# A change to a kernel

A Trainium2 kernel in Tile. Each change is traced through the code before it is run; then its result is given, and at the end why.

## The reference

~~~python
import numpy as np
import jax
import jax.numpy as jnp
def _softmax(x, axis=-1):
    return jax.nn.softmax(x, axis=axis)
def _gelu(x):
    return jax.nn.gelu(x, approximate=True)
def _silu(x):
    return jax.nn.silu(x)
def _sigmoid(x):
    return jax.nn.sigmoid(x)
def _layernorm(x, axis=-1, eps=1e-05):
    m = jnp.mean(x, axis=axis, keepdims=True)
    v = jnp.var(x, axis=axis, keepdims=True)
    return (x - m) / jnp.sqrt(v + eps)
def _scatter_add(tgt, idx, src, axis=0):
    return tgt.at[idx].add(src)
def _segment_sum(src, seg, n):
    return jax.ops.segment_sum(src, seg, n)
kernel_name = 'mk_flamingo_gated_d1_seqx_r4_0f3247'
def setup_inputs(seed: int=0):
    np.random.seed(seed)
    _w = jnp.asarray
    def _rec_inputs():
        import jax
        import jax.numpy as jnp
        _rk = jax.random.key(seed)
        x = -0.0003929 + 0.9999 * jax.random.normal(jax.random.fold_in(_rk, 1), (16, 112, 256), jnp.float32)
        _lenS = 112 - jax.random.randint(jax.random.fold_in(_rk, 7), (16,), 0, max(1, 112 // 4) + 1, jnp.int32)
        _lenS2 = 375 - jax.random.randint(jax.random.fold_in(_rk, 8), (16,), 0, max(1, 375 // 4) + 1, jnp.int32)
        _ctx_768P = jax.random.normal(jax.random.fold_in(_rk, 11), (16, 16, 192), jnp.float32)
        _ctx_768c = jax.random.dirichlet(jax.random.fold_in(_rk, 511), 0.3 * jnp.ones((16,), jnp.float32), (16, 375))
        _ctx_768t = jnp.einsum('bsk,bkd->bsd', _ctx_768c, _ctx_768P)
        _ctx_768t = _ctx_768t * jax.lax.rsqrt(jnp.mean(jnp.square(_ctx_768t)) + 1e-12) * 0.953939
        ctx_768 = 0.00095986 + 0.999812 * (_ctx_768t + 0.3 * jax.random.normal(jax.random.fold_in(_rk, 611), (16, 375, 192), jnp.float32))
        _validS = jnp.arange(112)[None, :] < _lenS[:, None]
        _validS2 = jnp.arange(375)[None, :] < _lenS2[:, None]
        _causal = jnp.tril(jnp.ones((112, 112), dtype=bool))
        mask_BxS2_bf1 = jnp.ones((16, 375), dtype=bool)
        _g = jax.random.normal(jax.random.fold_in(_rk, 9001), (2, 1), jnp.float32)
        _g = jnp.sign(_g) * jnp.maximum(jnp.abs(_g), 1.0) + (_g == 0) * 1.0
        g_xattn = _g[0]
        g_ffn = _g[1]
        return (x, ctx_768, mask_BxS2_bf1, g_xattn, g_ffn)
    x, ctx_768, mask_BxS2_bf1, g_xattn, g_ffn = _rec_inputs()
    def _L0_xattn_setup():
        import jax, jax.numpy as jnp
        import numpy as np
        DIM = 256
        CTX_DIM = 192
        HEADS = 16
        key = jax.random.key(seed)
        ks = jax.random.split(key, 7)
        B, N, M = (4, 1024, 64)
        x = jax.random.normal(ks[0], (B, N, DIM), dtype=jnp.float32)
        context = jax.random.normal(ks[1], (B, M, CTX_DIM), dtype=jnp.float32)
        context_mask = jnp.ones((B, M), dtype=bool)
        s_d = 1.0 / np.sqrt(DIM)
        s_c = 1.0 / np.sqrt(CTX_DIM)
        Wq = jax.random.normal(ks[2], (DIM, DIM), dtype=jnp.float32) * s_d
        Wk = jax.random.normal(ks[3], (CTX_DIM, DIM), dtype=jnp.float32) * s_c
        Wv = jax.random.normal(ks[4], (CTX_DIM, DIM), dtype=jnp.float32) * s_c
        Wo = jax.random.normal(ks[5], (DIM, DIM), dtype=jnp.float32) * s_d
        return {'x': x, 'context': context, 'context_mask': context_mask, 'Wq': Wq, 'Wk': Wk, 'Wv': Wv, 'Wo': Wo}
    _L0_xattn_all = _L0_xattn_setup()
    _L0_xattn_in = {k: v for k, v in _L0_xattn_all.items() if k in ('Wq', 'Wk', 'Wv', 'Wo')}
    del _L0_xattn_all
    def _L0_ffn_setup():
        import jax, jax.numpy as jnp
        import numpy as np
        D_MODEL, D_FF, N_EXPERTS, TOP_K = (256, 512, 8, 2)
        B, S = (2, 512)
        key = jax.random.key(seed)
        ks = jax.random.split(key, 6)
        sd = 1.0 / np.sqrt(D_MODEL)
        sf = 1.0 / np.sqrt(D_FF)
        return {'x': jax.random.normal(ks[0], (B, S, D_MODEL), jnp.float32), 'router_w': jax.random.normal(ks[1], (N_EXPERTS, D_MODEL), jnp.float32) * sd, 'gate_w': jax.random.normal(ks[2], (N_EXPERTS, D_MODEL, D_FF), jnp.float32) * sd, 'gate_b': jnp.zeros((N_EXPERTS, D_FF), jnp.float32), 'up_w': jax.random.normal(ks[3], (N_EXPERTS, D_MODEL, D_FF), jnp.float32) * sd, 'up_b': jnp.zeros((N_EXPERTS, D_FF), jnp.float32), 'down_w': jax.random.normal(ks[4], (N_EXPERTS, D_FF, D_MODEL), jnp.float32) * sf, 'down_b': jnp.zeros((N_EXPERTS, D_MODEL), jnp.float32)}
    _L0_ffn_all = _L0_ffn_setup()
    _L0_ffn_in = {k: v for k, v in _L0_ffn_all.items() if k in ('router_w', 'gate_w', 'gate_b', 'up_w', 'up_b', 'down_w', 'down_b')}
    del _L0_ffn_all
    return {'x': x, 'ctx_768': ctx_768, 'mask_BxS2_bf1': mask_BxS2_bf1, 'g_xattn': g_xattn, 'g_ffn': g_ffn, 'L0_xattn_Wq': _L0_xattn_in['Wq'], 'L0_xattn_Wk': _L0_xattn_in['Wk'], 'L0_xattn_Wv': _L0_xattn_in['Wv'], 'L0_xattn_Wo': _L0_xattn_in['Wo'], 'L0_ffn_router_w': _L0_ffn_in['router_w'], 'L0_ffn_gate_w': _L0_ffn_in['gate_w'], 'L0_ffn_gate_b': _L0_ffn_in['gate_b'], 'L0_ffn_up_w': _L0_ffn_in['up_w'], 'L0_ffn_up_b': _L0_ffn_in['up_b'], 'L0_ffn_down_w': _L0_ffn_in['down_w'], 'L0_ffn_down_b': _L0_ffn_in['down_b']}
def reference(x, ctx_768, mask_BxS2_bf1, g_xattn, g_ffn, L0_xattn_Wq, L0_xattn_Wk, L0_xattn_Wv, L0_xattn_Wo, L0_ffn_router_w, L0_ffn_gate_w, L0_ffn_gate_b, L0_ffn_up_w, L0_ffn_up_b, L0_ffn_down_w, L0_ffn_down_b):
    import jax
    import jax.numpy as jnp
    def _L0_xattn_ref(x, context, context_mask, Wq, Wk, Wv, Wo):
        import jax, jax.numpy as jnp
        import numpy as np
        DIM = 256
        CTX_DIM = 192
        HEADS = 16
        B, N, _ = x.shape
        M = context.shape[1]
        hd = DIM // HEADS
        scale = hd ** (-0.5)
        q = (x @ Wq).reshape(B, N, HEADS, hd).transpose(0, 2, 1, 3)
        k = (context @ Wk).reshape(B, M, HEADS, hd).transpose(0, 2, 1, 3)
        v = (context @ Wv).reshape(B, M, HEADS, hd).transpose(0, 2, 1, 3)
        scores = jnp.einsum('bhid,bhjd->bhij', q, k) * scale
        max_neg = -jnp.finfo(scores.dtype).max
        scores = jnp.where(context_mask[:, None, None, :], scores, max_neg)
        attn = jax.nn.softmax(scores, axis=-1)
        out = jnp.einsum('bhij,bhjd->bhid', attn, v)
        out = out.transpose(0, 2, 1, 3).reshape(B, N, DIM)
        return out @ Wo
    def _L0_ffn_ref(x, router_w, gate_w, gate_b, up_w, up_b, down_w, down_b):
        import jax, jax.numpy as jnp
        import numpy as np
        D_MODEL, D_FF, N_EXPERTS, TOP_K = (256, 512, 8, 2)
        B, S = (2, 512)
        b, s, d = x.shape
        xf = x.reshape(b * s, d)
        n = xf.shape[0]
        router_logits = xf @ router_w.T
        probs = jax.nn.softmax(router_logits, axis=-1)
        topv, topi = jax.lax.top_k(probs, TOP_K)
        mask = jnp.zeros_like(probs).at[jnp.arange(n)[:, None], topi].set(1.0)
        probs = probs * mask
        probs = probs / (probs.sum(axis=-1, keepdims=True) + 1e-09)
        g = jnp.einsum('nd,edf->nef', xf, gate_w) + gate_b
        u = jnp.einsum('nd,edf->nef', xf, up_w) + up_b
        h = jax.nn.silu(g) * u
        expert_out = jnp.einsum('nef,efd->ned', h, down_w) + down_b
        y = jnp.einsum('ne,ned->nd', probs, expert_out)
        return y.reshape(b, s, d)
    x = x + jnp.tanh(g_xattn[0]) * _L0_xattn_ref(_layernorm(x, axis=-1), ctx_768, mask_BxS2_bf1, L0_xattn_Wq, L0_xattn_Wk, L0_xattn_Wv, L0_xattn_Wo)
    x = x + jnp.tanh(g_ffn[0]) * _L0_ffn_ref(_layernorm(x, axis=-1), L0_ffn_router_w, L0_ffn_gate_w, L0_ffn_gate_b, L0_ffn_up_w, L0_ffn_up_b, L0_ffn_down_w, L0_ffn_down_b)
    return x
_drawn_inputs = setup_inputs
def setup_inputs(seed=0):
    import zlib
    import numpy as np
    out = dict(_drawn_inputs(seed))
    spreads = {'L0_ffn_gate_b': (0.0, 0.1), 'L0_ffn_up_b': (0.0, 0.1), 'L0_ffn_down_b': (0.0, 0.1)}
    factors = {}
    for name, (base, spread) in spreads.items():
        noise = np.random.default_rng([zlib.crc32(name.encode()), seed]).standard_normal(out[name].shape)
        drawn = base * np.exp(spread * noise) if base else spread * noise
        out[name] = jnp.asarray(drawn.astype(out[name].dtype))
    for name, factor in factors.items():
        out[name] = (out[name] * factor).astype(out[name].dtype)
    return out
~~~

## The kernel

This version passes the check below. Parts that the changes do not touch are left out, as marked.

~~~python
from contextlib import ExitStack
import concourse.bass as bass
import concourse.tile as tile
from concourse import mybir
from concourse.masks import make_identity
from concourse._compat import with_exitstack
F32 = mybir.dt.float32
I32 = mybir.dt.int32
AF = mybir.ActivationFunctionType
ALU = mybir.AluOpType
AX = mybir.AxisListType
PSUM = bass.MemoryType.PSUM
def merge(*lists):
    order = [
        ((i + 0.5) / len(steps), n, i) for n, steps in enumerate(lists) for i in range(len(steps))
    ]
    for _, n, i in sorted(order):
        lists[n][i]()
@with_exitstack
def kernel_body(
    ctx: ExitStack,
    tc: tile.TileContext,
# ... lines 23 to 39 left out
):
    nc = tc.nc
    B, N, D = x.shape
    C, M = ctxT.shape[1], ctxT.shape[2]
    H, HD = 16, 16
    E, _, F = gate_w.shape
    KD = D // 128
    CW = C - 128
    NG = H // 4
    R_MAX, R_MASK = HD, HD + 1
    KC = 125
    NKC = M // KC
    NF = F // 128
    T = B * N
    TOP = 2
    BLK = 128
    CAP = T
    NBLK = TOP * T // BLK + E - 1
    BMAX = CAP // BLK
    FIRST = B - 5
    NA = -(-(TOP * FIRST * N - E * (BLK - 1)) // BLK)
    NB = NBLK - NA
    MAIN = NB - 3
    SURE = -(-(TOP * T - E * (BLK - 1)) // BLK) - NA
    WB = 2 * F + D
    EPS = 1e-5
    BIG = 1e30
    PE, SP = mybir.EngineType.PE, mybir.EngineType.SP
    DVE, ACT = mybir.EngineType.DVE, mybir.EngineType.Activation
    POOL = mybir.EngineType.Pool
    const = ctx.enter_context(tc.tile_pool(name="const", bufs=1))
    small = ctx.enter_context(tc.tile_pool(name="small", bufs=2))
    wpool = ctx.enter_context(tc.tile_pool(name="w", bufs=1))
    dram = ctx.enter_context(tc.tile_pool(name="dram", bufs=1, space=bass.MemoryType.DRAM))
    normed = dram.tile([T, D], F32, name="normed", tag="normed")
    routed = dram.tile([E * CAP, 2], F32, name="routed", tag="routed")
    total = dram.tile([T + BLK, D], F32, name="total", tag="total")
    bias_d = dram.tile([E, WB], F32, name="bias_d", tag="bias_d")
    wg = wpool.tile([128, E, KD, F], F32, name="wg", tag="wg")
    wu = wpool.tile([128, E, KD, F], F32, name="wu", tag="wu")
    wd = wpool.tile([128, E, NF, D], F32, name="wd", tag="wd")
    def load_w(e):
        return [
            lambda: nc.scalar.dma_start(
                out=wg[:, e], in_=gate_w[e].rearrange("(k p) f -> p k f", p=128)
            ),
            lambda: nc.scalar.dma_start(
                out=wu[:, e], in_=up_w[e].rearrange("(k p) f -> p k f", p=128)
            ),
            lambda: nc.scalar.dma_start(
                out=wd[:, e], in_=down_w[e].rearrange("(k p) d -> p k d", p=128)
            ),
        ]
    ident = const.tile([128, 128], F32)
    make_identity(nc, ident)
    mhalf = const.tile([128, 1], F32)
    nc.gpsimd.memset(mhalf, -0.5)
    tiny = const.tile([128, 1], F32)
    nc.gpsimd.memset(tiny, 1e-9)
    rwT = const.tile([128, KD, E], F32)
    ones = const.tile([128, 128], F32)
    nc.gpsimd.memset(ones, 1.0)
    ahead = const.tile([N, N], F32)
    nc.gpsimd.affine_select(
        out=ahead, in_=ones[:N, :N], compare_op=ALU.is_gt, fill=0.0, base=0,
        pattern=[[1, N]], channel_multiplier=-1,
    )
    region = const.tile([128, E], F32)
    for e in range(E):
        nc.gpsimd.memset(region[:, e : e + 1], float(e * CAP))
    number_i = const.tile([N, B], I32)
    nc.gpsimd.iota(number_i, pattern=[[N, B]], base=0, channel_multiplier=1)
    number = const.tile([N, B], F32)
    nc.gpsimd.tensor_copy(number, number_i)
    lane_i = const.tile([128, 1], I32)
    nc.gpsimd.iota(lane_i, pattern=[[0, 1]], base=0, channel_multiplier=1)
    lane = const.tile([128, 1], F32)
    nc.gpsimd.tensor_copy(lane, lane_i)
    index_i = const.tile([128, NBLK], I32)
    nc.gpsimd.iota(index_i, pattern=[[1, NBLK]], base=0, channel_multiplier=0)
    index = const.tile([128, NBLK], F32)
    nc.gpsimd.tensor_copy(index, index_i)
    upto = const.tile([128, E, E], F32)
    nc.gpsimd.affine_select(
        out=upto, in_=ones[:, : E * E].rearrange("p (e i) -> p e i", i=E),
        compare_op=ALU.is_ge, fill=0.0, base=0, pattern=[[1, E], [-1, E]], channel_multiplier=0,
    )
    clear = const.tile([128, D], F32)
    nc.gpsimd.memset(clear, 0.0)
    counts = [const.tile([N, E], F32, name=f"counts{i}") for i in range(2)]
    nc.gpsimd.memset(counts[0], 0.0)
    with tc.tile_pool(name="lconst", bufs=1) as lc, tc.tile_pool(
        name="l2", bufs=2
    ) as l2, tc.tile_pool(name="pt", bufs=3) as ptp, tc.tile_pool(
        name="ps_s", bufs=2, space=PSUM
    ) as ps_s, tc.tile_pool(name="ps_m", bufs=3, space=PSUM) as ps_m, tc.tile_pool(
        name="ps_o", bufs=1, space=PSUM
    ) as ps_o, tc.manual_schedule(engines={PE, SP, DVE, ACT}), ExitStack() as room:
        ac = room.enter_context(tc.tile_pool(name="aconst", bufs=1))
        a2 = room.enter_context(tc.tile_pool(name="a2", bufs=2))
        ctx_tiles, xas, xss = {}, {}, {}
        def load_wide(tile, rows):
            nc.sync.dma_start(out=tile[:, 0, :], in_=rows[:128])
            for i in range(2):
                nc.sync.dma_start(out=tile[i * CW : (i + 1) * CW, 1, :], in_=rows[128:])
        def load_ctx(b):
            c = a2.tile([128, 2, M], F32, name=f"c_{b}", tag="c", bufs=3)
            load_wide(c, ctxT[b])
            ctx_tiles[b] = c
        def load_xa(b, q=nc.sync):
            xas[b] = a2.tile([N, D], F32, name=f"xa_{b}", tag="xa", bufs=3)
            q.dma_start(out=xas[b], in_=x[b])
        def load_xs(b):
            xss[b] = l2.tile([N, D], F32, name=f"xs_{b}", tag="xs", bufs=3)
            nc.sync.dma_start(out=xss[b], in_=x[b])
        mu = ac.tile([B, M], mybir.dt.uint8)
        nc.sync.dma_start(out=mu, in_=mask)
        load_xa(0, nc.scalar)
        load_ctx(0)
        stage_q = ac.tile([128, KD, D], F32, name="stage_q")
        nc.scalar.dma_start(out=stage_q, in_=wq.rearrange("(k p) d -> p k d", p=128))
        wk_sb = ac.tile([128, 2, D], F32)
        load_wide(wk_sb, wk)
        load_xa(1, nc.scalar)
        load_ctx(1)
        wv_sb = ac.tile([128, 2, D], F32)
        load_wide(wv_sb, wv)
        load_xa(2, nc.scalar)
        gates = const.tile([128, 2], F32)
        wo_sb = lc.tile([128, KD, D], F32)
        stage_b = ac.tile([128, 2, E * NF], F32, name="stage_b")
        def load_more():
            nc.sync.dma_start(out=gates[:, 0:1], in_=g_xattn.partition_broadcast(128))
            nc.sync.dma_start(out=gates[:, 1:2], in_=g_ffn.partition_broadcast(128))
            nc.sync.dma_start(out=wo_sb, in_=wo.rearrange("(k p) d -> p k d", p=128))
            nc.sync.dma_start(out=rwT, in_=routerT.rearrange("(k p) e -> p k e", p=128))
            nc.sync.dma_start(out=stage_b[:, 0, :], in_=gate_bT)
            nc.sync.dma_start(out=stage_b[:, 1, :], in_=up_bT)
            nc.sync.dma_start(out=bias_d[:, 2 * F :], in_=down_b)
            nc.sync.dma_start(out=total[T : T + BLK], in_=clear)
            nc.sync.dma_start(
                out=routed.rearrange("(p r) w -> p (r w)", p=128),
                in_=clear[:, : E * CAP * 2 // 128],
            )
        wqp = ac.tile([128, KD * H, 32], F32)
        nc.gpsimd.memset(wqp, 0.0)
        nc.gpsimd.tensor_copy(
            wqp[:, :, 0:HD], stage_q.rearrange("p k (h d) -> p (k h) d", d=HD)
        )
        id4 = ident.rearrange("p (r d) -> p r d", d=32)
        row_max = ac.tile([128, 1], F32)
        nc.vector.reduce_sum(row_max, id4[:, :, R_MAX], axis=AX.X)
        row_mask = ac.tile([128, 1], F32)
        nc.vector.reduce_sum(row_mask, id4[:, :, R_MASK], axis=AX.X)
        k_sb = [
            (lc if i == (B - 1) % 3 else ac).tile([128, NG, M], F32, name=f"k{i}")
            for i in range(3)
        ]
        v_sb = [
            (lc if i == (B - 1) % 2 else ac).tile([KC, NKC, H // 2, 3, HD], F32, name=f"v{i}")
            for i in range(2)
        ]
        mt = ac.tile([N, NG, 4, 32], F32)
        def set_keys(i):
            nc.scalar.copy(
                k_sb[i].rearrange("p g m -> p (g m)"), row_max.to_broadcast([128, NG * M])
            )
        set_keys(0)
        scrap = lc.tile([1, 1], F32)
        iota_e = lc.tile([N, E], F32)
        valid = ac.tile([B, 1], F32)
        nc.vector.reduce_max(valid, mu, axis=AX.X)
        valid_b = ac.tile([B, 128], F32)
        nc.vector.tensor_copy(valid_b, valid.to_broadcast([B, 128]))
        low = ac.tile([B, 1], F32)
        nc.vector.tensor_scalar(low, valid, BIG, None, ALU.mult)
        vps = ps_m.tile([128, 512], F32, name="vps", tag="m")
        nc.tensor.transpose(vps[:, :B], valid_b, ident[:B, :B])
        q_scale = ac.tile([128, B], F32)
        mb = ac.tile([B, M], F32)
        tg = const.tile([128, 2], F32)
        def bias_rows():
            for i in range(2):
                bps = ps_m.tile([128, 512], F32, name=f"bps{i}", tag="m")
                nc.tensor.transpose(bps[: E * NF, :128], stage_b[:, i, :], ident)
                bsb = small.tile([E * NF, 128], F32, name=f"bsb{i}", tag=f"bsb{i}", bufs=1)
                nc.scalar.copy(bsb, bps[: E * NF, :128])
                nc.sync.dma_start(
                    out=bias_d[:, i * F : (i + 1) * F].rearrange("e (k p) -> e k p", p=128),
                    in_=bsb,
                )
        st = [{} for _ in range(B)]
        pairs = [{} for _ in range(B // 2)]
        def apart(ins, b, what):
            if b >= FIRST:
                tc.declare_no_dep(ins.ins, group=what + "_first", reason="rows of others")
                tc.add_to_no_dep_group(what + "_late", ins.ins)
        def first(ins, j, what):
            if j < NA:
                tc.declare_no_dep(ins.ins, group=what + "_late", reason="rows of others")
                tc.add_to_no_dep_group(what + "_first", ins.ins)
        def ln_stats(s, src):
            stats = small.tile([N, nc.vector.BN_STATS_DIM], F32, name="stats", tag="stats")
            nc.vector.bn_stats(stats, src)
            s["mv"] = small.tile([N, nc.vector.BN_AGGR_DIM], F32, name="mv", tag="mv", bufs=4)
            nc.vector.bn_aggr(s["mv"], stats)
            ve = small.tile([N, 1], F32, name="ve", tag="ve")
            nc.vector.tensor_scalar_add(ve, s["mv"][:, 1:2], EPS)
            s["rstd"] = small.tile([N, 1], F32, name="rstd", tag="rstd", bufs=4)
            nc.gpsimd.tensor_tensor(s["rstd"], ve, mhalf[:N], ALU.pow)
        def ln_apply(s, src, dst):
            nc.vector.tensor_scalar(
                dst, src, s["mv"][:, 0:1], s["rstd"], ALU.subtract, ALU.mult
            )
        def norm_a(b):
            ln_stats(st[b], xas[b])
        def norm_b(b):
            st[b]["xn"] = a2.tile([N, D], F32, name=f"xn_{b}", tag="xn")
            ln_apply(st[b], xas[b], st[b]["xn"])
        def turn_x(b):
            pr = pairs[b // 2]
            if b % 2 == 0:
                pr["xnT"] = a2.tile([128, KD, 2, N], F32, name=f"xnT_{b}", tag="xnT")
            ps = ps_m.tile([128, 512], F32, name=f"xt_{b}", tag="m")
            for k in range(KD):
                nc.tensor.transpose(
                    ps[:, k * N : (k + 1) * N],
                    st[b]["xn"][:, k * 128 : (k + 1) * 128],
                    ident[:N, :N],
                )
            nc.scalar.activation(
                pr["xnT"][:, :, b % 2, :],
                ps[:, : KD * N].rearrange("p (k n) -> p k n", n=N),
                AF.Copy,
                scale=q_scale[:, b : b + 1],
            )
        def queries(b):
            pr, u = pairs[b // 2], b % 2
            if u == 0:
                pr["q1"] = a2.tile([128, NG, 2 * N], F32, name=f"q1_{b}", tag="q1")
            ps = ps_m.tile([128, 512], F32, name=f"q_{b}", tag="m")
            for j in range(2):
                g = 2 * u + j
                for k in range(KD):
                    nc.tensor.matmul(
                        ps[:, j * 2 * N : (j + 1) * 2 * N],
                        lhsT=wqp[:, k * H + 4 * g : k * H + 4 * g + 4, :],
                        rhs=pr["xnT"][:, k],
                        start=(k == 0),
                        stop=(k == KD - 1),
                    )
            nc.vector.tensor_scalar(
                pr["q1"][:, 2 * u : 2 * u + 2, :],
                ps[:, : 4 * N].rearrange("p (j n) -> p j n", j=2),
                row_mask,
                None,
                ALU.add,
            )
        def masks(b):
            for r in range(4):
                row = 32 * r + R_MASK
                nc.sync.dma_start(
                    out=k_sb[b % 3][row : row + 1],
                    in_=mb[b : b + 1].unsqueeze(1).to_broadcast([1, NG, M]),
                )
        def keys(b, j):
            c = ctx_tiles[b]
            if j == 0:
                st[b]["kc"] = a2.tile([128, 2, M], F32, name=f"kc_{b}", tag="kc", bufs=1)
            ps = st[b]["kp", j] = ps_m.tile([128, 512], F32, name=f"kp_{b}_{j}", tag="m")
            nc.tensor.matmul(
                ps[:, :M], lhsT=wk_sb[:, 0, j * 128 : (j + 1) * 128], rhs=c[:, 0, :],
                start=True, stop=False,
            )
        def keys_end(b):
            c = ctx_tiles[b]
            for j in range(2):
                rows = slice(j * CW, (j + 1) * CW)
                nc.tensor.matmul(
                    st[b]["kp", j][:, :M],
                    lhsT=wk_sb[rows, 1, j * 128 : (j + 1) * 128],
                    rhs=c[rows, 1, :],
                    start=False, stop=True,
                )
            for j in range(2):
                keys_out(b, j)
        def keys_out(b, j):
            ps = st[b]["kp", j]
            nc.scalar.copy(st[b]["kc"][:, j, :], ps[:, :M])
            if j == 1:
                kt, kc = k_sb[b % 3], st[b]["kc"]
                for r in range(4):
                    for gh in range(2):
                        q = nc.scalar if b == 0 and gh else nc.sync
                        q.dma_start(
                            out=kt[32 * r : 32 * r + HD, gh : NG : 2, :],
                            in_=kc[64 * gh + 16 * r : 64 * gh + 16 * r + HD],
                        )
        def values(b, chunks):
            ct = ctx_tiles[b]
            pss = []
            for c in chunks:
                ps = ps_m.tile([128, 512], F32, name=f"vp_{b}_{c}", tag="m")
                pss.append(ps)
                nc.tensor.matmul(
                    ps[:KC, :D], lhsT=ct[:, 0, c * KC : (c + 1) * KC], rhs=wv_sb[:, 0, :],
                    start=True, stop=False,
                )
            for i, (c, ps) in enumerate(zip(chunks, pss)):
                rows = slice(i * CW, (i + 1) * CW)
                nc.tensor.matmul(
                    ps[:KC, :D],
                    lhsT=ct[rows, 1, c * KC : (c + 1) * KC],
# ... lines 353 to 355 left out
            for c, ps in zip(chunks, pss):
                nc.scalar.copy(
                    v_sb[b % 2][:, c, :, 0:3:2, :],
                    ps[:KC, :D].rearrange("p (h t d) -> p h t d", t=2, d=HD),
                )
        def maxima(b, u):
            g, rp = divmod(u, 2)
            q1, kt = pairs[b // 2]["q1"], k_sb[b % 3]
            ps = ps_s.tile([128, 2, 512], F32, name=f"s_{b}_{u}", tag="s")
            def head(j):
                rows = slice(32 * (2 * rp + j), 32 * (2 * rp + j) + 32)
                nc.tensor.matmul(
                    ps[:N, j, :M],
                    lhsT=q1[rows, g, (b % 2) * N : (b % 2 + 1) * N],
                    rhs=kt[rows, g, :],
                    start=True,
                    stop=True,
                )
            def empty():
                nc.vector.reduce_max(
                    mt[:, g, 2 * rp : 2 * rp + 2, R_MAX], ps[:N, :, :M], axis=AX.X
                )
            return [lambda j=j: head(j) for j in range(2)], empty
        def q_less_max(b):
            ps = ps_m.tile([128, 512], F32, name=f"mt_{b}", tag="m")
            for g in range(NG):
                nc.tensor.transpose(
                    ps[:, g * N : (g + 1) * N],
                    mt[:, g].rearrange("p r d -> p (r d)"),
                    ident[:N, :N],
                )
            st[b]["q2"] = l2.tile([128, NG, N], F32, name=f"q2_{b}", tag="q2")
            nc.vector.tensor_tensor(
                st[b]["q2"],
                pairs[b // 2]["q1"][:, :, (b % 2) * N : (b % 2 + 1) * N],
                ps[:, : NG * N].rearrange("p (g n) -> p g n", n=N),
                ALU.subtract,
            )
        def scores(b, u):
            c, rp = divmod(u, 2)
            q2, kt = st[b]["q2"], k_sb[b % 3]
            ps = ps_s.tile([128, 2, 512], F32, name=f"st_{b}_{u}", tag="s")
            def group(g):
                for j in range(2):
                    rows = slice(32 * (2 * rp + j), 32 * (2 * rp + j) + 32)
                    nc.tensor.matmul(
                        ps[:KC, j, g * N : (g + 1) * N],
                        lhsT=kt[rows, g, c * KC : (c + 1) * KC],
                        rhs=q2[rows, g, :],
                        start=True,
                        stop=True,
                    )
            def empty():
                pt = st[b][u] = ptp.tile([KC, 2, NG * N], F32, name=f"pt_{b}_{u}", tag="pt")
                nc.scalar.activation(pt, ps[:KC, :, : NG * N], AF.Exp)
            return [lambda g=g: group(g) for g in range(NG)], empty
        def both(i, first, second):
            units = [
                what(i + shift, u) for what, shift, u in (first, second) if 0 <= i + shift < B
            ]
            merge(*(steps for steps, _ in units))
            for _, empty in units:
                empty()
        def weighted(b, c):
            if c == 0:
                st[b]["o"] = ps_o.tile([128, 512], F32, name=f"o_{b}", tag="o")
# ... lines 422 to 433 left out
            if c == NKC - 1:
                st[b]["osb"] = l2.tile([128, NG * N], F32, name=f"osb_{b}", tag="osb", bufs=1)
                nc.scalar.copy(st[b]["osb"], o[:, : NG * N])
        def turn_o(b):
            s = st[b]
            ps = ps_m.tile([128, 512], F32, name=f"ot_{b}", tag="m")
# ... lines 440 to 444 left out
            rd = small.tile([N, H // 2, 2], F32, name="rd", tag="rd")
            nc.vector.reciprocal(rd, o4[:, :, 1:3, 0])
            s["on"] = l2.tile([N, H // 2, 2, HD], F32, name=f"on_{b}", tag="on", bufs=1)
# ... lines 448 to 453 left out
        def turn_on(b):
            s = st[b]
            ps = ps_m.tile([128, 512], F32, name=f"ont_{b}", tag="m")
            on = s["on"].rearrange("p h t d -> p (h t d)")
            for k in range(KD):
                nc.tensor.transpose(
                    ps[:, k * N : (k + 1) * N], on[:, k * 128 : (k + 1) * 128], ident[:N, :N]
                )
            s["onT"] = l2.tile([128, KD * N], F32, name=f"onT_{b}", tag="onT", bufs=1)
            nc.scalar.copy(s["onT"], ps[:, : KD * N])
        def project(b):
            s, xb = st[b], xss[b]
            ps = ps_m.tile([128, 512], F32, name=f"pr_{b}", tag="m")
# ... lines 467 to 479 left out
        def norm2(b):
            s = st[b]
            s["row"] = l2.tile([N, D], F32, name=f"row_{b}", tag="row")
            ln_apply(s, xss[b], s["row"])
            nc.sync.dma_start(out=normed[b * N : (b + 1) * N], in_=s["row"])
            s["ent"] = small.tile([N, TOP, 2], F32, name=f"ent_{b}", tag="ent", bufs=3)
            nc.gpsimd.tensor_copy(
                s["ent"][:, :, 0], number[:, b : b + 1].to_broadcast([N, TOP])
            )
        def turn_x2(b):
            s = st[b]
            ps = ps_m.tile([128, 512], F32, name=f"x2t_{b}", tag="m")
            for k in range(KD):
                nc.tensor.transpose(
                    ps[:, k * N : (k + 1) * N],
                    s["row"][:, k * 128 : (k + 1) * 128],
                    ident[:N, :N],
                )
            s["x2"] = l2.tile([128, KD * N], F32, name=f"x2_{b}", tag="x2", bufs=1)
            nc.scalar.copy(s["x2"], ps[:, : KD * N])
        def logits(b):
            s = st[b]
            lp = ps_m.tile([128, 512], F32, name=f"lg_{b}", tag="m")
            for k in range(KD):
                nc.tensor.matmul(
                    lp[:N, :E], lhsT=s["x2"][:, k * N : (k + 1) * N], rhs=rwT[:, k, :],
                    start=(k == 0), stop=(k == KD - 1),
                )
            mx = small.tile([N, 1], F32, name="mx", tag="mx")
            nc.vector.reduce_max(mx, lp[:N, :E], axis=AX.X)
            ex = small.tile([N, E], F32, name="ex", tag="ex")
            nc.vector.tensor_scalar(ex, lp[:N, :E], mx, None, ALU.subtract)
            s["exp_in"] = ex
        def logits_exp(b):
            s = st[b]
            s["ex"] = small.tile([N, E], F32, name="exx", tag="exx")
            nc.scalar.activation(s["ex"], s["exp_in"], AF.Exp)
        def choose(b):
            s = st[b]
            sm = small.tile([N, 1], F32, name="sm", tag="sm")
            nc.vector.reduce_sum(sm, s["ex"], axis=AX.X)
            nc.vector.reciprocal(sm, sm)
            pr = small.tile([N, E], F32, name="pr", tag="pr")
            nc.vector.tensor_scalar(pr, s["ex"], sm, None, ALU.mult)
            top = small.tile([N, 8], F32, name="top", tag="top")
            nc.vector.max(top, pr)
            which = small.tile([N, 8], mybir.dt.uint32, name="which", tag="which")
            nc.vector.max_index(which, top, pr)
            tot = small.tile([N, 1], F32, name="tot", tag="tot")
            nc.vector.scalar_tensor_tensor(
                tot, top[:, 0:1], top[:, 1:2], tiny[:N], ALU.add, ALU.add
            )
            nc.vector.reciprocal(tot, tot)
# ... lines 533 to 535 left out
            own = small.tile([N, TOP], F32, name="own", tag="own")
            nc.vector.tensor_copy(own, which[:, 0:TOP])
            s["ch"] = small.tile([N, TOP, E], F32, name="ch", tag="ch")
            nc.vector.tensor_tensor(
                s["ch"],
                iota_e.unsqueeze(1).to_broadcast([N, TOP, E]),
                own.unsqueeze(2).to_broadcast([N, TOP, E]),
                ALU.is_equal,
            )
            s["sel"] = small.tile([N, E], F32, name="sel", tag="sel")
            nc.vector.tensor_tensor(s["sel"], s["ch"][:, 0], s["ch"][:, 1], ALU.add)
        def place(b):
            s = st[b]
            pos = ps_m.tile([128, 512], F32, name=f"pos_{b}", tag="m")
            nc.tensor.matmul(pos[:N, :E], lhsT=ahead, rhs=s["sel"], start=True, stop=False)
            nc.tensor.matmul(
                pos[:N, :E], lhsT=ones[:N, :N], rhs=counts[b % 2], start=False, stop=True
            )
            nc.vector.tensor_tensor(counts[(b + 1) % 2], counts[b % 2], s["sel"], ALU.add)
            at = small.tile([N, E], F32, name="at", tag="at")
            nc.vector.tensor_tensor(at, pos[:N, :E], region[:N], ALU.add)
            both = small.tile([N, TOP, E], F32, name="both", tag="both")
            nc.vector.tensor_tensor(
                both, s["ch"], at.unsqueeze(1).to_broadcast([N, TOP, E]), ALU.mult
            )
            picked = small.tile([N, TOP], F32, name="picked", tag="picked")
            nc.vector.reduce_sum(picked, both, axis=AX.X)
            slot = small.tile([N, TOP], I32, name="slot", tag="slot")
            nc.vector.tensor_copy(slot, picked)
            for k in range(TOP):
                if b >= FIRST:
                    nc.gpsimd.memset(scrap, 0.0)
                ins = nc.gpsimd.indirect_dma_start(
                    out=routed,
                    out_offset=bass.IndirectOffsetOnAxis(slot[:, k : k + 1], 0),
                    in_=s["ent"][:, k, :],
                    in_offset=None,
                )
                tc.declare_no_dep(
# ... lines 575 to 581 left out
        def fetch(i):
            if 0 <= i + 2 < B and i + 2 > 1:
                load_ctx(i + 2)
            if 0 < i + 1 < B:
                masks(i + 1)
            if 2 < i + 6 < B:
                load_xa(i + 6)
            if 0 <= i - 1 < B:
                load_xs(i - 1)
            if i >= 1:
                for _ in range(2):
                    if bulk:
                        bulk.pop(0)()
        def tm(t, m):
            return both, (scores, -1, t), (maxima, 0, m)
        order = [
            (keys, 1, 0), (q_less_max, -1), (keys, 1, 1), (choose, -4), (queries, 2),
            (norm_a, 5), (keys_end, 1),
            tm(0, 1), (turn_o, -2), (turn_x2, -3), (turn_x, 4),
            tm(1, 0), (turn_on, -2), (place, -4), (norm_b, 5), (values, 0, (0, 1)),
            tm(2, 3), (weighted, -1, 0), (logits, -3), (logits_exp, -3),
            tm(3, 2), (project, -2),
            tm(4, 5), (weighted, -1, 1), (norm2, -2),
            tm(5, 4), (values, 0, (2,)),
            (both, (maxima, 0, 6), (maxima, 0, 7)), (weighted, -1, 2),
        ]
        norm_a(0)
        nc.vector.tensor_scalar_mul(q_scale, vps[:, :B], HD**-0.5)
        norm_a(1)
        norm_b(0)
        norm_b(1)
        nc.vector.tensor_scalar(mb, mu, 1.0, low, ALU.subtract, ALU.mult)
        masks(0)
        for b in range(3, 5):
            load_xa(b)
        turn_x(0)
        turn_x(1)
        keys(0, 0)
        keys(0, 1)
        keys_end(0)
        norm_a(2)
        norm_b(2)
        norm_a(3)
        nc.gpsimd.memset(mt, 0.0)
        norm_b(3)
        for i in range(2):
            nc.gpsimd.memset(v_sb[i], 1.0)
        nc.gpsimd.tensor_copy(iota_e, index[:N, :E])
        load_xa(5)
        set_keys(1)
        queries(0)
        queries(1)
        fetch(0)
        keys(1, 0)
        keys(1, 1)
        keys_end(1)
        set_keys(2)
        load_more()
        first_order = [
            (both, (maxima, 0, 0), (maxima, 0, 1)), (values, 0, (0, 1)), (norm_a, 4),
            (both, (maxima, 0, 2), (maxima, 0, 3)), (turn_x, 2),
            (both, (maxima, 0, 4), (maxima, 0, 5)), (turn_x, 3), (values, 0, (2,)), (norm_b, 4),
            (both, (maxima, 0, 6), (maxima, 0, 7)), (queries, 2), (turn_x, 4), (norm_a, 5),
            (norm_b, 5),
        ]
        plan = {}
        def row_counts():
            ps = ps_m.tile([128, 512], F32, name="cps", tag="m")
            nc.tensor.matmul(
                ps[:, :E], lhsT=ones[:N, :], rhs=counts[plan["n"] % 2], start=True, stop=True
            )
            return ps[:, :E]
        def sums_of(rows, factor, out, name):
            sums = lc.tile([128, E, E], F32, name=name)
            nc.vector.scalar_tensor_tensor(
                sums, upto, factor, rows.unsqueeze(1).to_broadcast([128, E, E]),
                ALU.mult, ALU.mult,
            )
            nc.vector.reduce_sum(out, sums, axis=AX.X)
        def whole_blocks(nb, count, most, name):
            more = lc.tile([128, E, most], F32, name=name)
            full = [128, E, most]
            nc.vector.scalar_tensor_tensor(
                more,
                index[:, 1 : most + 1].unsqueeze(1).to_broadcast(full),
                float(BLK),
                count.unsqueeze(2).to_broadcast(full),
                ALU.mult,
                ALU.is_le,
            )
            nc.vector.reduce_sum(nb, more, axis=AX.X)
        first_a = lc.tile([128, NA], I32)
        expert_a = lc.tile([128, NA], I32)
        base_a = lc.tile([128, E], F32)
        taken = lc.tile([128, E], F32)
        behind = lc.tile([128, E], F32)
        nb_a = lc.tile([128, E], F32)
        end_a = lc.tile([128, E], F32)
        begin_a = lc.tile([128, E], F32)
        past_a = lc.tile([128, NA, E], F32)
        own_a = lc.tile([128, NA, E], F32)
        at_a = lc.tile([128, NA], F32)
        def plan_first():
            full = [128, NA, E]
            pa = {}
            def rows():
                plan["n"] = FIRST
                pa["count"] = row_counts()
            return [
# ... lines 691 to 694 left out
                lambda: nc.vector.tensor_tensor(
                    past_a,
                    end_a.unsqueeze(1).to_broadcast(full),
                    index[:, :NA].unsqueeze(2).to_broadcast(full),
                    ALU.is_le,
                ),
                lambda: nc.vector.reduce_sum(at_a, past_a, axis=AX.X),
                lambda: nc.vector.tensor_scalar(expert_a, at_a, float(E - 1), None, ALU.min),
                lambda: nc.vector.scalar_tensor_tensor(
                    base_a, begin_a, -float(BLK), region, ALU.mult, ALU.add
                ),
                lambda: nc.vector.tensor_scalar(
                    own_a[:, :, 0:1], past_a[:, :, 0:1], -1.0, 1.0, ALU.mult, ALU.add
                ),
                lambda: nc.vector.tensor_tensor(
                    own_a[:, :, 1:E], past_a[:, :, 0 : E - 1], past_a[:, :, 1:E], ALU.subtract
                ),
                lambda: nc.vector.tensor_tensor(
                    own_a, own_a, base_a.unsqueeze(1).to_broadcast(full), ALU.mult
                ),
                lambda: nc.vector.reduce_sum(at_a, own_a, axis=AX.X),
                lambda: nc.vector.scalar_tensor_tensor(
                    first_a, index[:, :NA], float(BLK), at_a, ALU.mult, ALU.add
                ),
            ]
        def plan_taken():
            nc.vector.tensor_scalar(behind, begin_a, float(NA), None, ALU.min)
            nc.vector.scalar_tensor_tensor(
                taken, end_a, float(NA), behind, ALU.min, ALU.subtract
            )
            nc.vector.scalar_tensor_tensor(
                behind, taken, float(BLK), region, ALU.mult, ALU.add
            )
        bs = [{} for _ in range(NBLK)]
        ents = lc.tile([BLK, NBLK, 2], F32, name="ents")
        toks = lc.tile([BLK, NBLK], I32, name="toks")
        LEAD = 4
        columns = {"a": (first_a, expert_a)}
        def of_block(j):
            return ("a", j) if j < NA else ("b", j - NA)
        def load_list(j):
            which, n = of_block(j)
            at = nc.values_load(
                columns[which][0][0:1, n : n + 1],
                engines=[SP], min_val=0, max_val=E * CAP - BLK,
            )
            first(
                nc.sync.dma_start(out=ents[:, j, :], in_=routed[bass.ds(at, BLK), :]), j, "lists"
            )
        def tokens(j, n):
            nc.vector.tensor_copy(toks[:, j : j + n], ents[:, j : j + n, 0])
        def gather(j):
            bs[j]["x"] = ptp.tile([BLK, D], F32, name=f"x_{j}", tag="x", bufs=LEAD + 1)
            nc.gpsimd.indirect_dma_start(
                out=bs[j]["x"],
                out_offset=None,
                in_=normed[: FIRST * N] if j < NA else normed,
                in_offset=bass.IndirectOffsetOnAxis(toks[:, j : j + 1], 0),
            )
# ... lines 754 to 784 left out
        rp = room.enter_context(tc.tile_pool(name="rows", bufs=3))
        hp = room.enter_context(tc.tile_pool(name="h", bufs=2))
        room.enter_context(tc.manual_schedule(engines={POOL}))
        def load_bias(j):
            which, n = of_block(j)
            ex = nc.values_load(
                columns[which][1][0:1, n : n + 1], engines=[SP], min_val=0, max_val=E - 1
            )
            bs[j]["b"] = rp.tile([BLK, WB], F32, name=f"b_{j}", tag="b", bufs=4)
            nc.sync.dma_start(
                out=bs[j]["b"],
                in_=bias_d[bass.ds(ex, 1)].partition_broadcast(BLK).rearrange("p o w -> p (o w)"),
            )
        pp = room.enter_context(tc.tile_pool(name="plan", bufs=1))
        E2 = 2 * E
        def column(name, n=1, d=None, dtype=F32):
            return pp.tile([128, n] if d is None else [128, n, d], dtype, name=name)
# ... lines 802 to 809 left out
        where, at, left, expert, here, aside = (
            column(n, NB) for n in ("where", "at", "left", "expert", "here", "aside")
        )
# ... lines 813 to 815 left out
        tos = pp.tile([BLK, MAIN - SURE], I32, name="tos")
        aimed = column("aimed", MAIN - SURE)
        V = nc.vector
        def by_column(t):
            return t.unsqueeze(1).to_broadcast([128, NB, E2])
        def by_part(t):
            return t.unsqueeze(2).to_broadcast([128, NB, E2])
        def plan_lanes():
            V.tensor_scalar(spare, lane, float(T), None, ALU.add)
            V.tensor_scalar(spare_n, spare, -1.0, None, ALU.mult)
            V.tensor_scalar(sizes[:, E:], region, 0.0, float(BLK), ALU.mult, ALU.add)
        def plan_rest():
            def rows():
                plan["n"] = B
                V.tensor_copy(count, row_counts())
            def experts():
                parts = [128, NB, 2, E]
                V.tensor_tensor(
                    work.rearrange("p n (h e) -> p n h e", e=E),
                    own.rearrange("p n (h e) -> p n h e", e=E),
                    index[:, :E].unsqueeze(1).unsqueeze(1).to_broadcast(parts),
                    ALU.mult,
                )
# ... lines 839 to 880 left out
        def targets(j, n):
            tokens(j, n)
            n = min(n, NA + MAIN - SURE - j)
            if n > 0:
                m = slice(j - NA, j - NA + n)
                V.tensor_tensor(aimed[:, m], ents[:, j : j + n, 0], here[:, m], ALU.mult)
                V.tensor_tensor(tos[:, m], aimed[:, m], aside[:, m], ALU.add)
        def turn(j):
            s = bs[j]
            ps = ps_m.tile([128, 512], F32, name=f"bx_{j}", tag="m")
            for k in range(KD):
                nc.tensor.transpose(
                    ps[:, k * BLK : (k + 1) * BLK], s["x"][:, k * 128 : (k + 1) * 128], ident
                )
            s["xT"] = rp.tile([128, KD, BLK], F32, name=f"xT_{j}", tag="xT")
            nc.scalar.copy(s["xT"].rearrange("p k n -> p (k n)"), ps[:, : KD * BLK])
        def gate(j):
            s = bs[j]
            which, n = of_block(j)
            s["e"] = nc.values_load(
                columns[which][1][0:1, n : n + 1], engines=[PE], min_val=0, max_val=E - 1
            )
            s["ps"] = ps_s.tile([128, 2, 512], F32, name=f"gu_{j}", tag="s")
            product(j, 0, wg)
        def product(j, i, w):
            s = bs[j]
            for k in range(KD):
                nc.tensor.matmul(
                    s["ps"][:, i, :F],
                    lhsT=s["xT"][:, k, :],
                    rhs=w[:, bass.ds(s["e"], 1), k, :].rearrange("p o f -> p (o f)"),
                    start=(k == 0),
                    stop=(k == KD - 1),
                )
        def up(j):
            product(j, 1, wu)
            gated(j)
            upped(j)
        def with_bias(j, i):
            s = bs[j]
            nc.vector.tensor_tensor(
                s["gu"][:, i], s["ps"][:, i, :F], s["b"][:, i * F : (i + 1) * F], ALU.add
            )
        def gated(j):
            s = bs[j]
            s["gu"] = hp.tile([BLK, 2, F], F32, name=f"gu_{j}", tag="gu")
            with_bias(j, 0)
            s["sg"] = hp.tile([BLK, F], F32, name=f"sg_{j}", tag="sg")
            nc.scalar.activation(s["sg"], s["gu"][:, 0], AF.Tanh, scale=0.5)
        def upped(j):
            s = bs[j]
            with_bias(j, 1)
            gu, sg = s["gu"], s["sg"]
            nc.vector.scalar_tensor_tensor(sg, sg, 1.0, gu[:, 0], ALU.add, ALU.mult)
            s["h"] = hp.tile([BLK, F], F32, name=f"h_{j}", tag="h")
            nc.vector.tensor_tensor(s["h"], sg, gu[:, 1], ALU.mult)
            s["pb"] = hp.tile([BLK, D], F32, name=f"pb_{j}", tag="pb", bufs=3)
            nc.scalar.activation(
                s["pb"], s["b"][:, 2 * F :], AF.Copy, scale=ents[:, j, 1:2]
            )
        def turn_h(j):
            s = bs[j]
            ps = ps_m.tile([128, 512], F32, name=f"ht_{j}", tag="m")
            for f in range(NF):
                nc.tensor.transpose(
                    ps[:, f * BLK : (f + 1) * BLK], s["h"][:, f * 128 : (f + 1) * 128], ident
                )
            s["hT"] = hp.tile([128, NF, BLK], F32, name=f"hT_{j}", tag="hT")
            nc.scalar.activation(
                s["hT"].rearrange("p k n -> p (k n)"), ps[:, : NF * BLK], AF.Copy, scale=0.5
            )
        def down(j):
            s = bs[j]
            pd = ps_m.tile([128, 512], F32, name=f"pd_{j}", tag="m")
# ... lines 955 to 962 left out
            y = hp.tile([BLK, D], F32, name=f"y_{j}", tag="y", bufs=4)
# ... lines 964 to 984 left out
        FULL, LAST = NA + MAIN - SURE, NA + MAIN
# ... lines 986 to 1001 left out
            def begin(j=j):
                gate(j)
                turn(j + 1)
            pieces += [begin, lambda j=j: up(j), lambda j=j: others(j)]
        def ending():
            j = LAST - 1
            gate(j)
            gated(j)
            down(j - 2)
            turn_h(j - 1)
            product(j, 1, wu)
            upped(j)
            down(j - 1)
            turn_h(j)
            down(j)
        pieces.append(ending)
        def blocks(n):
            for _ in range(n):
                pieces.pop(0)()
        def exps(u):
            for step in (unit := scores(B - 1, u))[0]:
                step()
            unit[1]()
# ... lines 1025 to 1111 left out
def kernel(**inputs):
# ... lines 1113 to 1115 left out
    def bias_rows(a):
        e, f = a.shape
        return a.reshape(e * f // 128, 128).T
# ... lines 1119 to 1139 left out
    for name, v in given.items():
        v = np.ascontiguousarray(v)
        arrays[f"in_{name}_dram"] = v
        args.append(
            nc.dram_tensor(
# ... lines 1145 to 1147 left out
    args.append(nc.dram_tensor("out_dram", a["x"].shape, F32, kind="ExternalOutput").ap())
# ... lines 1149 to 1153 left out
~~~

## The check

Each version is built for the chip and then run in the instruction-level simulator with its race detector on. The run must end, and the outputs must be finite and agree with the reference within bounds. A version can fail by a data race, a semaphore race, a deadlock, NaN or inf, wrong values, a read of memory that it has not written, or a refusal by the build. The simulator fills memory that was never written with NaN and refuses most reads of bytes that still belong to an earlier tile. Tile gives a tile its slot at its first write; tiles of one tag take their slots in the order in which the code first writes them, while other ready work may be reordered; a deadlock over slots is found when the kernel is built. The race detector takes semaphore waits and drains, with what follows from them, as order. Queue order serves between TensorE's matmuls and transposes, except in the row-tile case below; on another engine it does not order a compute instruction's write after an earlier compute instruction's read, whatever the distance. It also counts as data races, when nothing orders them, two engines on one PSUM bank and 32-partition quadrant, reads included; two matmuls from different row tiles of one tiling mode into one bank and quadrant; and two Pool instructions in which different Q7 cores both read or both write the same 16 partitions, the cores being counted from each operand's start partition. A wait on an engine's compute instruction covers its earlier compute instructions. Most reads of SBUF or PSUM bytes last written under another tensor's name are refused, padding included.

## Change 1, to the kernel above

~~~diff
--- before.py
+++ after.py
@@ -156,8 +156,8 @@
         nc.sync.dma_start(out=mu, in_=mask)
         load_xa(0, nc.scalar)
         load_ctx(0)
-        stage_q = ac.tile([128, KD, D], F32, name="stage_q")
-        nc.scalar.dma_start(out=stage_q, in_=wq.rearrange("(k p) d -> p k d", p=128))
+        wq_sb = ac.tile([128, KD, D], F32)
+        nc.scalar.dma_start(out=wq_sb, in_=wq.rearrange("(k p) d -> p k d", p=128))
         wk_sb = ac.tile([128, 2, D], F32)
         load_wide(wk_sb, wk)
         load_xa(1, nc.scalar)
@@ -181,11 +181,6 @@
                 out=routed.rearrange("(p r) w -> p (r w)", p=128),
                 in_=clear[:, : E * CAP * 2 // 128],
             )
-        wqp = ac.tile([128, KD * H, 32], F32)
-        nc.gpsimd.memset(wqp, 0.0)
-        nc.gpsimd.tensor_copy(
-            wqp[:, :, 0:HD], stage_q.rearrange("p k (h d) -> p (k h) d", d=HD)
-        )
         id4 = ident.rearrange("p (r d) -> p r d", d=32)
         row_max = ac.tile([128, 1], F32)
         nc.vector.reduce_sum(row_max, id4[:, :, R_MAX], axis=AX.X)
@@ -199,10 +194,15 @@
             (lc if i == (B - 1) % 2 else ac).tile([KC, NKC, H // 2, 3, HD], F32, name=f"v{i}")
             for i in range(2)
         ]
+        q_sb = [ac.tile([128, NG, 2 * N], F32, name=f"q{i}") for i in range(2)]
         mt = ac.tile([N, NG, 4, 32], F32)
         def set_keys(i):
             nc.scalar.copy(
                 k_sb[i].rearrange("p g m -> p (g m)"), row_max.to_broadcast([128, NG * M])
+            )
+        def set_queries(i):
+            nc.vector.tensor_copy(
+                q_sb[i].rearrange("p g n -> p (g n)"), row_mask.to_broadcast([128, NG * 2 * N])
             )
         set_keys(0)
         scrap = lc.tile([1, 1], F32)
@@ -275,26 +275,25 @@
             )
         def queries(b):
             pr, u = pairs[b // 2], b % 2
-            if u == 0:
-                pr["q1"] = a2.tile([128, NG, 2 * N], F32, name=f"q1_{b}", tag="q1")
+            q1 = pr["q1"] = q_sb[b // 2 % 2]
             ps = ps_m.tile([128, 512], F32, name=f"q_{b}", tag="m")
-            for j in range(2):
-                g = 2 * u + j
-                for k in range(KD):
-                    nc.tensor.matmul(
-                        ps[:, j * 2 * N : (j + 1) * 2 * N],
-                        lhsT=wqp[:, k * H + 4 * g : k * H + 4 * g + 4, :],
-                        rhs=pr["xnT"][:, k],
-                        start=(k == 0),
-                        stop=(k == KD - 1),
+            for k in range(KD):
+                nc.tensor.matmul(
+                    ps[:, : 2 * N],
+                    lhsT=wq_sb[:, k, u * 128 : (u + 1) * 128],
+                    rhs=pr["xnT"][:, k],
+                    start=(k == 0),
+                    stop=(k == KD - 1),
+                )
+            qc = a2.tile([128, 2 * N], F32, name=f"qc_{b}", tag="qc")
+            nc.vector.tensor_copy(qc, ps[:, : 2 * N])
+            for r in range(4):
+                for gh in range(2):
+                    q = nc.scalar if b < 2 and gh else nc.sync
+                    q.dma_start(
+                        out=q1[32 * r : 32 * r + HD, 2 * u + gh, :],
+                        in_=qc[64 * gh + 16 * r : 64 * gh + 16 * r + HD],
                     )
-            nc.vector.tensor_scalar(
-                pr["q1"][:, 2 * u : 2 * u + 2, :],
-                ps[:, : 4 * N].rearrange("p (j n) -> p j n", j=2),
-                row_mask,
-                None,
-                ALU.add,
-            )
         def masks(b):
             for r in range(4):
                 row = 32 * r + R_MASK
@@ -595,14 +594,14 @@
         def tm(t, m):
             return both, (scores, -1, t), (maxima, 0, m)
         order = [
-            (keys, 1, 0), (q_less_max, -1), (keys, 1, 1), (choose, -4), (queries, 2),
+            (queries, 2), (keys, 1, 0), (q_less_max, -1), (keys, 1, 1), (choose, -4),
             (norm_a, 5), (keys_end, 1),
-            tm(0, 1), (turn_o, -2), (turn_x2, -3), (turn_x, 4),
-            tm(1, 0), (turn_on, -2), (place, -4), (norm_b, 5), (values, 0, (0, 1)),
+            tm(0, 1), (turn_o, -2), (values, 0, (2,)),
+            tm(1, 0), (turn_x2, -3), (turn_on, -2), (place, -4), (turn_x, 4), (norm_b, 5),
             tm(2, 3), (weighted, -1, 0), (logits, -3), (logits_exp, -3),
             tm(3, 2), (project, -2),
             tm(4, 5), (weighted, -1, 1), (norm2, -2),
-            tm(5, 4), (values, 0, (2,)),
+            tm(5, 4), (values, 0, (0, 1)),
             (both, (maxima, 0, 6), (maxima, 0, 7)), (weighted, -1, 2),
         ]
         norm_a(0)
@@ -610,6 +609,7 @@
         norm_a(1)
         norm_b(0)
         norm_b(1)
+        set_queries(0)
         nc.vector.tensor_scalar(mb, mu, 1.0, low, ALU.subtract, ALU.mult)
         masks(0)
         for b in range(3, 5):
@@ -636,6 +636,7 @@
         keys(1, 1)
         keys_end(1)
         set_keys(2)
+        set_queries(1)
         load_more()
         first_order = [
             (both, (maxima, 0, 0), (maxima, 0, 1)), (values, 0, (0, 1)), (norm_a, 4),
~~~

### Trace

1. The diff, hunk by hunk:
- `stage_q` becomes `wq_sb`, `[128, KD, D]` in `ac`, loaded by the ScalarE queue.
- `wqp` (`[128, 32, 32]`), its memset and its Pool copy go.
- `q_sb`, two fixed tiles `[128, 4, 224]` in `ac`, and `set_queries(i)`, a VectorE fill from `row_mask`, are added.
- `queries(b)` drops the rotating `q1` tag. Two matmuls fill `ps[:, :224]`, VectorE copies them to `qc` (tag `qc`, 2 slots), and eight DMAs spread them into `q_sb[b // 2 % 2]`.
- `order`: `queries` moves to the front, ahead of `q_less_max`; `turn_x2` and `turn_x` move into the second `tm` row; the two `values` entries swap.
- `set_queries(0)` comes before `masks(0)`, `set_queries(1)` after `set_keys(2)`.

2. Constants: B=16, N=112, D=256, KD=2, H=16, HD=16, NG=4, M=375. Space per partition: `wqp` frees 32*32*4 = 4096 bytes. The old `q1` slots were 2*3584 bytes and `q_sb` is 2*3584 bytes. `qc` adds 2*896 = 1792 bytes. The total shrinks.

3. Does the head layout survive? The old lhsT `wqp[:, k*H + 4*g : k*H + 4*g + 4, :]` put head 4g+r at partitions 32r..32r+15 of group g. The new product puts column u*128+p on partition p, so head 8u + p//16. The DMA takes p = 64gh+16r.. into group 2u+gh at row 32r. Head 4(2u+gh)+r equals 8u+4gh+r. For u=1, gh=1, r=3: p=112..127, head 15, group 3, row 96. This agrees with the old placement.

4. Are the other rows right? `row_mask` sums `id4[:, :, R_MASK]`, so it is 1 on partitions 32r+17 and 0 elsewhere. `set_queries` copies that to all 896 columns, and the DMAs write only rows 32r..32r+15. Row 17 stays 1 and row 16 stays 0, as the old `tensor_scalar` add left them. `set_queries(0)` stands before `queries(0)`. `set_queries(1)` stands before `queries(2)` of `first_order`, the first user of `q_sb[1]`. Every byte that `maxima` reads over 32 rows has been written under the name q0 or q1.

5. Operand legality: lhsT is `[128, 128]`, rhs is `[128, 2, 112]`, and the output has 224 fp32 columns inside one bank. VectorE empties PSUM into SBUF in fp32. The DMAs run SBUF to SBUF, with partitions in dim 0 on both sides and a contiguous last dim of 224. None touches PSUM. No objection here.

6. Does `queries` at the front still find `xnT`? In trip i, `queries(i+2)` with i even needs halves i+2 and i+3. `turn_x(i+3)` ran in trip i-1. With i odd the pair is (i+1, i+2), already turned. In trip 0, `first_order` has `turn_x` 2 and 3 ahead of `queries` 2. The two `xnT` slots suffice: `turn_x(i+4)` with i even opens a third pair only when the pair before (i+2, i+3) has had its last `queries`, in trip i-1. `norm_b(i+5)` still follows `turn_x(i+4)`, so the `xn` slots rotate as before.

7. Does the swap of the `values` entries hurt? `values(i)` writes `v_sb[i % 2]`, whose former readers are `weighted(i-2, c)` in trip i-1. In trip i, `weighted(i-1, c)` reads the other buffer. Chunks (0,1) and (2) touch different slices. All are written before trip i+1. `turn_x2(i-3)` reads `row_{i-3}`, made in trip i-1, and `logits(i-3)` still comes later. Both close.

8. Who still reads the `q_sb` buffer that `queries` overwrites? The readers of pair p are `maxima(b, u)` in trip b and `q_less_max(b)` in trip b+1, which takes `pairs[b // 2]["q1"][:, :, (b % 2) * N : (b % 2 + 1) * N]`.
- Trip 1: `queries(3)`: 3//2%2 = 1, so it writes `q_sb[1]`. `q_less_max(0)` reads `q_sb[0]`. Clean.
- Trip 2: `queries(4)`: 4//2%2 = 0, so it writes `q_sb[0]`. `q_less_max(1)` reads pair 0, which is `q_sb[0]` too.
- `order` now begins `(queries, 2), (keys, 1, 0), (q_less_max, -1)`. The write of pair 2 precedes, in the code, the last read of pair 0.

9. What exactly is overwritten? `queries(4)` has u=0, so its DMAs write groups 0 and 1 over all 224 columns, batch 1's columns 112..223 among them. Those then hold the queries of batch 5. `q_less_max(1)` forms `q2` for batch 1 with groups 0 and 1 from batch 5's queries less batch 1's maxima. Groups 2 and 3 are still pair 0's, since `queries(5)` comes in trip 3. So heads 0 to 7 of batch 1 are wrong.

10. Could slots or waits rescue it? The old `q1` was a fresh tile under a rotating tag, and a write placed ahead of the last read would have shown as a slot problem. `q_sb` holds fixed tiles, so there is no release to wait for. Dependencies are taken from traced order: the DMAs wait for the `maxima` reads of the old pair, and the later read in `q_less_max` waits for the DMAs. The accesses are ordered, so there is no race, and the order is the wrong one. VectorE and SP are under `manual_schedule`, so their written order stands. No cycle forms: the DMAs need `qc`, `qc` needs PE, and PE needs `xnT` from earlier trips.

11. Does it repeat? In trip 8, `queries(10)`: 10//2%2 = 1; `q_less_max(7)`: pair 3, 3%2 = 1. Same clash. In trip 12, `queries(14)` uses `q_sb[1]` and `q_less_max(11)` has pair 5, `q_sb[1]`. From trip 14 on no batch i+2 below 16 exists, so batches 13 and 15 are intact. Batches 1, 3, 5, 7, 9 and 11 are damaged. Odd trips do not clash, because the batch i-1 is even and its pair has the other parity.

12. Are the results finite, and large enough to see? The scores of batch 5's queries against batch 1's keys have the usual spread. Subtracting batch 1's maxima leaves exponents of a few units, so `AF.Exp` stays finite and the denominators positive. The queries come from independent rows of x, so half the heads get unrelated attention weights. The gate is at least tanh(1) = 0.76 in size, and the later top-2 routing may also flip. The error is far above rounding.

13. The lines that drive `order` are left out; each entry's form (function, shift, arguments) gives the call as read above. `project`, `turn_o`, `values`, `weighted`, `choose` and `place` are partly left out, and nothing found rests on them.

14. Weighing: layout, fill, space and legality close. The one fault is the early overwrite of `q_sb` in even trips, certain on every schedule and ordered by dependencies. It should show as finite but wrong outputs, first in batch 1.

Verdict before the run: it gives wrong values (chance of passing: 4 in 100).

### Result

The version gave wrong values.

~~~text
output 0 (16, 112, 256): relative error 1.247e-01 (under 2e-2 is asked for); farthest at (1, 110, 235): 0.16075026988983154 for -1.590635061264038
~~~

## Trying a fix

Steps 8 to 11 found it. Batch 1 in `(1, 110, 235)` is the first batch they name; `1.247e-01` against `2e-2` is the error over the whole output. A repair must trace `q_less_max(i-1)` before `queries(i+2)`; reordering `order` does that without a third `q_sb`.

~~~diff
--- before.py
+++ after.py
@@ -595,5 +595,5 @@
             return both, (scores, -1, t), (maxima, 0, m)
         order = [
-            (queries, 2), (keys, 1, 0), (q_less_max, -1), (keys, 1, 1), (choose, -4),
+            (keys, 1, 0), (q_less_max, -1), (queries, 2), (keys, 1, 1), (choose, -4),
             (norm_a, 5), (keys_end, 1),
             tm(0, 1), (turn_o, -2), (values, 0, (2,)),
~~~

In trip 2 `q_less_max(1)` now reads `q_sb[0]` before the DMAs of `queries(4)` write it, and trips 4 to 12 follow suit. The DMAs wait for that read. With tag "m", `kp_..._0` holds one of three slots, and the `mt_` and `q_` tiles are emptied without waiting for `keys_end`, so `keys(1)` gets a slot. No space is added. The left-out driver of `order` and a hidden second fault are the remaining risks. Chance of passing: 91 in 100.

The patched version passed the check.

The pass confirms the cause and the forecast: the patch cures the fault, in the simulator (the patched version was not run on a chip). It gives up `queries` as the first entry, yet keeps it ahead of `(keys, 1, 1)`. "A repair must trace" is too strong: a third buffer, which keeps pair p+2 off pair p, would also do. With two buffers only the eight DMAs, in even trips, have to follow `q_less_max`. The matmuls and the copy to `qc` could stand first if split off. The driver of `order` is left out.

## Why change 1 failed

The rule comes from the code: a fixed tile keeps only its last write, and dependencies follow the written order. The later read waits for the DMAs, so no race is reported. In the kernel before the change `q_less_max` stood before `queries`, and `q1` was a fresh tile of a rotating tag. The compiled order itself is wrong, so a chip would give wrong values too (not run).

The trace in hindsight. The verdict of the trace was right, by the real cause. Steps 8 and 9 decided it, and they hold. Recounted: 4096, 3584 and 1792 bytes, 896 columns, and trips 2, 8 and 12 agree with the code. The result settles the question in step 12 whether the error is large enough to see. Step 12's size of the exponents and its routing flips were guesses; step 10's remark on the rotating tag was not run. Step 13 rightly admits that the driver of `order` is left out; the trip numbering was inferred from the entries. The patched version passed with one entry of `order` moved, so the rest of the change, as steps 3 to 7 read it, gave no fault in that run.

To carry over. When a rotating tile becomes a set of fixed buffers, or when stages that use such buffers move, check that each write over a buffer stands, in the written order, after the last read of what it replaces; here, for each parity of the trip, the write of pair p+2 after the last read of pair p. Dependency tracking orders a misplaced write faithfully and raises no race.
